# A change to a kernel

A Trainium2 kernel in raw Bass. Each change is traced through the code before it is run; then its result is given, and at the end why.

## The inputs

From the reference program:

~~~python
kernel_name = 'mk_lm_tower_d1_tok_ids768_r4_644d17'
~~~

The reference program's inputs, by name, type and shape:

~~~text
x: int32 [32, 256]
L0_tok_embedding: float32 [8000, 192]
L0_tok_pos_enc: float32 [256, 192]
L0_tok_ln_g: float32 [4, 192]
L0_tok_ln_b: float32 [4, 192]
L0_tok_Win: float32 [4, 384, 192]
L0_tok_b_in: float32 [4, 384]
L0_tok_convw: float32 [4, 192, 4]
L0_tok_convb: float32 [4, 192]
L0_tok_Wd: float32 [4, 192, 192]
L0_tok_bd: float32 [4, 192]
L0_tok_WB: float32 [4, 192, 192]
L0_tok_bB: float32 [4, 192]
L0_tok_WC: float32 [4, 192, 192]
L0_tok_bC: float32 [4, 192]
L0_tok_Wout: float32 [4, 192, 192]
L0_tok_bout: float32 [4, 192]
L0_attn_wq: float32 [192, 192]
L0_attn_bq: float32 [192]
L0_attn_wk: float32 [192, 192]
L0_attn_bk: float32 [192]
L0_attn_wv: float32 [192, 192]
L0_attn_bv: float32 [192]
L0_attn_wo: float32 [192, 192]
L0_attn_bo: float32 [192]
L0_ffn_weight_t: int8 [192, 192]
L0_ffn_bias: float32 [192]
~~~

## The kernel

This version passes the check below. Parts that the changes do not touch are left out, as marked.

~~~python
from contextlib import ExitStack
import numpy as np
import concourse.bass as bass
from concourse import mybir
F32 = mybir.dt.float32
I32 = mybir.dt.int32
U32 = mybir.dt.uint32
BF16 = mybir.dt.bfloat16
ALU = mybir.AluOpType
ACT = mybir.ActivationFunctionType
AX = mybir.AxisListType.X
P = 128
D = 192
HI, LO = 128, 64
S = 256
CT = 4
NV = 12
(V_G, V_B, V_BU, V_BV, V_W0, V_W1, V_W2, V_W3, V_CB, V_BD, V_BB, V_BC) = range(NV)
UV_H, UV_L, UV_V, UV_COLS = 0, 128, 256, 384
Z_H, Z_LC, B_PAD, B_H, C_H, Z_COLS = 0, 128, 256, 448, 576, 704
B_LOW = (B_PAD + 64, B_PAD)
EPS = 1e-5
H, DH = 12, 16
R = 4
HS = 64
AUG = 3 * DH
EFF = 0.02 * 0.01
ROUND = 1.5 * 2.0 ** 23
F32R = mybir.dt.float32r
I8 = mybir.dt.int8
def wait(eng, sem, value):
    if isinstance(value, int) and value <= 0:
        return
    eng.wait_ge(sem, value)
def build(nc, tokens, embedding, pos_enc, w_uv_d, w_z_d, w_o_d, gain_d, vec_d, bout, w_qkv_d, b_qkv_d, w_out_d,
          b_out_d, w_ffn_d, b_ffn_d, rope_d, out):
    L = w_uv_d.shape[1]
    V = embedding.shape[0]
    NT = tokens.shape[0]
    NCH = NT // CT
    ITEMS = L * NCH
    FIRST = 4
    with ExitStack() as ctx:
        def sb(name, shape, dt=F32):
            return ctx.enter_context(nc.sbuf_tensor(name, shape, dt))
        def ps(name):
            return ctx.enter_context(nc.psum_tensor(name, [P, 512], F32))
        def sem(name):
            return ctx.enter_context(nc.semaphore(name))
        vec = sb("vec", [P, L, 2, NV])
        gain = sb("gain", [P, L, 3, 2])
        bo_row = sb("bo_row", [P, L, D])
        pos = sb("pos", [P, 2, D])
        ident = sb("ident", [P, P])
        ones = sb("ones", [P, 1])
        const = sb("const", [P, 3, CT])
        x = sb("x", [P, NT * D])
        w_qkv = sb("w_qkv", [P, 2, 3 * D])
        b_qkv = sb("b_qkv", [P, 3 * D])
        w_out = sb("w_out", [P, 2, D])
        b_out = sb("b_out", [P, D])
        w_ffn_words = sb("w_ffn_words", [P, 2, D // 4], I32)
        w_ffn = sb("w_ffn", [P, 2, D], BF16)
        b_ffn = sb("b_ffn", [P, D])
        rope = sb("rope", [P, 2, 2, 2, R])
        identb = sb("identb", [P, P], BF16)
        identr = sb("identr", [P, P], F32R)
        tok_i = sb("tok_i", [NT, P], I32)
        tok_f = sb("tok_f", [NT, P])
        tok_n = sb("tok_n", [NT, P])
        idx = sb("idx", [P, NT + CT], I32)
        idx4 = sb("idx4", [P, FIRST, CT], I32)
        emb = sb("emb", [P, FIRST, CT * D])
        layers_memory = ctx.enter_context(ExitStack())
        def sa(name, shape, dt=F32):
            return layers_memory.enter_context(nc.sbuf_tensor(name, shape, dt))
# ... lines 77 to 81 left out
        w_z = sa("w_z", [P, 2, 2, Z_COLS], F32R)
        w_z_rest = sa("w_z_rest", [P, 2, 2, Z_COLS], F32R)
        w_o = sa("w_o", [P, L, 2, D])
        stats = sa("stats", [P, CT, 6])
# ... lines 86 to 93 left out
        uc_l = sa("uc_l", [P, 2, S])
        ucr_h = sa("ucr_h", [P, 2, 2 * S], F32R)
        ucr_l = sa("ucr_l", [P, 2, 2 * S], F32R)
        ucr_r = sa("ucr_r", [P, 2, 2 * S], F32R)
        sv_h = sa("sv_h", [P, 2, 2 * S])
# ... lines 99 to 110 left out
        qk_rows = sb("qk_rows", [P, 2, 2, 2 * D])
        parts = sb("parts", [P, 2, 2, 2, H, HS], F32R)
        q_t = sb("q_t", [P, 2, H // 2, S], F32R)
        k_t = sb("k_t", [P, 2, H // 2, S], F32R)
        v_rows = sb("v_rows", [P, 2, 2, D])
        v_aug = sb("v_aug", [P, 2, 2, H, 2 * DH])
        probs = sb("probs", [P, 2, 2, 4 * S])
        mx = sb("mx", [P, 2, 2, H])
        mx_t = sb("mx_t", [H, 2, S], F32R)
        rot = sb("rot", [P, 2, 2 * H, 2, R])
        xn1 = sb("xn1", [P, 2, 2, D])
        h1_t = sb("h1_t", [P, 2 * S])
        o_t = sb("o_t", [P, 3 * S])
        o_sum = sb("o_sum", [P, 2, H])
        o_rows = sb("o_rows", [P, 2, D])
        or_t = sb("or_t", [P, 2 * S])
        xn2 = sb("xn2", [P, 2, D])
        xq = sb("xq", [P, 2, D], BF16)
        xq_t = sb("xq_t", [P, 2 * S], BF16)
        st2 = sb("st2", [P, 4, 6])
        mv2 = sb("mv2", [P, 4, 2])
        lnt2 = sb("lnt2", [P, 3, 4])
        rstd2 = sb("rstd2", [P, 4])
        y_out = sb("y_out", [P, 2, 2, D])
        (B_UH, B_VH, B_UVL, B_ZH, B_ZCL, B_BH, B_BL, B_CH) = [ps(f"bank{i}") for i in range(8)]
        B_T = (B_BH, B_BL, B_CH)
        B_O = (B_UH, B_ZH)
        s_w = sem("s_w")
        s_tok = sem("s_tok")
        s_ident = sem("s_ident")
        s_identr = sem("s_identr")
        s_ones = sem("s_ones")
        s_pad = sem("s_pad")
        s_zero = sem("s_zero")
        s_nbd = sem("s_nbd")
        s_tokstep = sem("s_tokstep")
        s_tokT = sem("s_tokT")
        s_idx = sem("s_idx")
        s_idx4 = sem("s_idx4")
        s_emb = [sem(f"s_emb{k}") for k in range(FIRST)]
        s_pos = sem("s_pos")
        s_wo = sem("s_wo")
        s_layer = [sem(f"s_layer{l}") for l in range(L)]
        gain_spread = sem("gain_spread")
        means_done = sem("means_done")
        w_centred = sem("w_centred")
        w_biased = sem("w_biased")
        w_rounded = sem("w_rounded")
        w_split = sem("w_split")
# ... lines 160 to 176 left out
        uc_ready = sem("uc_ready")
# ... lines 178 to 181 left out
        dh_ready = sem("dh_ready")
        decay_ready = sem("decay_ready")
        b_done = sem("b_done")
        c_done = sem("c_done")
# ... lines 186 to 196 left out
        names = """stats2_done var2_ready ln2_step rstd2_ready xn1_ready t1_done h1_ready qk_done qk_saved roped hi_ready parts_ready v_done v_saved
            v_placed tr_done tr_saved s_done max_done mt_done mt_saved st_done exp_done av_done
            ot_saved or_done o_step o_ready ott_done ott_saved wo_done x1_biased x1_ready xn2_ready
            q_step xq_ready xt_done xt_saved ff_done x2_biased y_ready""".split()
        (stats2_done, var2_ready, ln2_step, rstd2_ready, xn1_ready, t1_done, h1_ready, qk_done, qk_saved, roped, hi_ready, parts_ready, v_done, v_saved,
         v_placed, tr_done, tr_saved, s_done, max_done, mt_done, mt_saved, st_done, exp_done, av_done,
         ot_saved, or_done, o_step, o_ready, ott_done, ott_saved, wo_done, x1_biased, x1_ready, xn2_ready,
         q_step, xq_ready, xt_done, xt_saved, ff_done, x2_biased, y_ready) = [sem(name) for name in names]
        def half(b):
            return slice(b * LO, (b + 1) * LO)
        def tile_of(c, k):
            return bass.ds((c * CT + k) * D, D)
        def steps(eng, step):
            LEAD = 6
# ... lines 211 to 224 left out
        def item(n):
            return (n, n // NCH, n % NCH, n % 2) if 0 <= n < ITEMS else None
        def first_of_layer(it):
            return isinstance(it[0], int) and it[2] == 0
        def ahead(n, k):
            return min(n + k, ITEMS) if isinstance(n, int) else n + k
        PREP_SPREAD, PREP_MEANS, PREP_CENTRE, PREP_ROUND, PREP_SPLIT = 2, 3, 4, 4, 5
        def prepared(l, k, place):
            return l + 1 if k == place and l + 1 < L else None
        SEQ = NT // 2
        LEAD2 = 10
        def steps2(eng, step):
            for m in range(LEAD2):
                step(lambda lag, m=m: m if lag is None else seq(m - lag))
            with eng.Fori(0, (SEQ - LEAD2) // 2) as j:
                for s in range(2):
                    step(lambda lag, s=s, j=j: LEAD2 + s + 2 * j if lag is None else (
                        LEAD2 + s - lag + 2 * j, (LEAD2 + s - lag) % 2))
            for m in range(SEQ, SEQ + 7):
                step(lambda lag, m=m: m if lag is None else seq(m - lag))
        def seq(n):
            return (n, n % 2) if 0 <= n < SEQ else None
        def rows_of(n, k):
            return bass.ds((2 * n + k) * D, D)
        B_S, B_ST, B_OT, B_OT2 = (B_UH, B_VH), (B_UVL, B_ZH), B_BH, B_BL
        B_W = (B_ZCL, B_CH)
        B_H1, B_MT, B_QK, B_OR, B_V, B_OTT, B_FF, B_WO = (
            B_W[1], B_W[0], (B_W[0], B_W[1]), (B_W[1], B_W[0]), B_W[0], B_W[1], B_W[1], B_W[1])
        B_HEADS = [B_W[k] for k in (0, 1, 0, 1, 0, 0)]
        B_XT = B_OT2[:, S:2 * S]
        block = ctx.enter_context(nc.Block())
        @block.sync
        def _(sp):
            sp.dma_start(tok_i[:], tokens).then_inc(s_tok, 16)
            sp.dma_start(pos[:], pos_enc.rearrange("(h p) d -> p h d", p=P)).then_inc(s_pos, 16)
            sp.dma_start(gain[:], gain_d).then_inc(s_w, 16)
            sp.dma_start(vec[:], vec_d).then_inc(s_w, 16)
            def layer_loads(l):
                wait(sp, w_split, 4 * l)
                sp.dma_start(raw_uv[:], w_uv_d[:, l]).then_inc(s_layer[l], 16)
                sp.dma_start(raw_z[:], w_z_d[:, l]).then_inc(s_layer[l], 16)
            layer_loads(0)
            for n in range(2):
                sp.wait_ge(s_emb[n], 16 * CT)
            sp.dma_start(w_o[:], w_o_d).then_inc(s_wo, 16)
            for i in range(L):
                sp.dma_start(bo_row[:, i, :], bout[i:i + 1, :].broadcast_to([P, D])).then_inc(s_wo, 16)
            for k, (lo, hi) in enumerate(((0, P), (P, D))):
                sp.dma_start(w_qkv[0:hi - lo, k, :], w_qkv_d[lo:hi]).then_inc(s_w2, 16)
                sp.dma_start(w_out[0:hi - lo, k, :], w_out_d[lo:hi]).then_inc(s_w2, 16)
# ... lines 275 to 297 left out
        W_LAYER = 16 * 2
        W2_ALL = 16 * 10
        @block.gpsimd
        def _(pool):
# ... lines 302 to 306 left out
            def index(n, c, s):
                e = n if isinstance(n, int) and n < FIRST else s
                if not isinstance(n, int) or n >= FIRST:
                    wait(pool, x_loaded, n - 1)
                    wait(pool, s_idx4, n)
                nc.gpsimd.tensor_copy(idx4[:, e, :], idx[:, bass.ds(c * CT, CT)]).then_inc(s_idx4, 1)
            def gather(n, c, s):
                e = n if isinstance(n, int) and n < FIRST else s
                for k in range(CT):
                    nc.gpsimd.indirect_dma_start(
                        out=emb[:, e, k * D:(k + 1) * D], out_offset=None, in_=embedding,
                        in_offset=bass.IndirectOffsetOnAxis(ap=idx4[:, e, k:k + 1], axis=0)).then_inc(s_emb[e], 16)
# ... lines 319 to 328 left out
            LN = 6
# ... lines 330 to 349 left out
            def bias_rows(it):
                if it is None:
                    return
                n, l, c, s = it
                if n == 0 if isinstance(n, int) else False:
                    pool.wait_ge(s_wo, 16 * (1 + L))
                wait(pool, xs_ready, n + 1)
                wait(pool, uc_ready, n - 1)
                rows = x[:, bass.ds(c * CT * D, CT * D)].rearrange("p (k d) -> p k d", d=D)
                nc.gpsimd.tensor_tensor(rows, rows, bo_row[:, l, :][:, None, :].broadcast_to([P, CT, D]),
                                        ALU.add).then_inc(x_biased, 1)
            inverse_deviation(item(0))
            def step(at, l, k):
                for lag, stage in ((-4, index), (-3, gather)):
                    it = at(lag)
                    if it is not None and it[1] == 0 and (l > 0 or k is None or k - lag >= FIRST):
                        stage(it[0], it[2], it[3])
                inverse_deviation(at(-1))
                bias_rows(at(0))
# ... lines 369 to 371 left out
            nc.gpsimd.memset(parts[:, :, :, :, :, AUG:HS].bitcast(F32), 0.0).then_inc(s_const, 1)
            nc.gpsimd.memset(v_aug[:, :, :, :, DH:2 * DH], 0.0).then_inc(s_const, 1)
            pool.wait_ge(s_const, 2)
            for s in range(2):
                nc.gpsimd.memset(parts[:, s, :, 1, :, AUG:AUG + 1].bitcast(F32), 1.0).then_inc(s_const, 1)
                nc.gpsimd.memset(v_aug[:, s, :, :, DH:DH + 1], 1.0).then_inc(s_const, 1)
            def add_rows(n, bias, sem_):
                r = x[:, bass.ds(n * 2 * D, 2 * D)].rearrange("p (k d) -> p k d", d=D)
                nc.gpsimd.tensor_tensor(r, r, bias[:][:, None, :].broadcast_to([P, 2, D]), ALU.add).then_inc(sem_, 1)
# ... lines 381 to 400 left out
            def step2(at):
                it = at(3)
                if it is not None:
# ... lines 404 to 406 left out
                    nc.gpsimd.tensor_tensor(
                        v_aug[:, s, :, :, 0:DH], v_rows[:, s].rearrange("p k (h d) -> p k h d", d=DH),
                        b_qkv[:, 2 * D:3 * D].rearrange("p (h d) -> p h d", d=DH)[:, None].broadcast_to([P, 2, H, DH]),
                        ALU.add).then_inc(v_placed, 1)
                inverse_deviation2(at(None))
                it = at(1)
                if it is not None:
                    n, s = it
                    for t in range(2):
                        wait(pool, qk_saved, 2 * n + t + 1)
                        wait(pool, roped, 4 * n + 2 * t)
                        w = qk_rows[:, s, t].rearrange("p (h i d) -> p h i d", i=2, d=DH // 2)[:, :, :, 0:R]
                        for i in range(2):
                            nc.gpsimd.tensor_tensor(rot[:, 0, :, i, :], w[:, :, 1 - i, :],
# ... lines 421 to 426 left out
                    for t in range(2):
                        wait(pool, hi_ready, 2 * n + t + 1)
                        for o, at_ in ((0, DH), (1, 2 * DH)):
                            last = nc.gpsimd.tensor_tensor(
                                parts[:, s, t, o, :, at_:at_ + DH],
                                qk_rows[:, s, t, o * D:(o + 1) * D].rearrange("p (h d) -> p h d", d=DH),
                                parts[:, s, t, o, :, 0:DH].bitcast(F32), ALU.subtract)
                        last.then_inc(parts_ready, 1)
                it = at(0)
# ... lines 436 to 444 left out
            steps2(pool, step2)
        @block.tensor
        def _(pe):
            pe.wait_ge(s_ident, 2)
            pe.wait_ge(s_tokstep, 4)
            nc.tensor.transpose(B_ZH[:, 0:NT], tok_n[:], ident[0:NT, 0:NT]).then_inc(s_tokT, 1)
            pe.wait_ge(s_ones, 1)
            pe.wait_ge(s_identr, 1)
            def means(l):
                pe.wait_ge(s_layer[l], W_LAYER)
                pe.wait_ge(gain_spread, 2 * (l + 1))
                nc.tensor.matmul(B_VH[:, 0:UV_COLS], gain_rows[:, 0, :], raw_uv[:, 0, :], start=True, stop=False)
                nc.tensor.matmul(B_VH[:, 0:UV_COLS], gain_rows[0:LO, 1, :], raw_uv[0:LO, 1, :], start=False, stop=True)
                for g in range(3):
                    c = slice(g * P, (g + 1) * P)
                    o = B_VH[:, UV_COLS + g:UV_COLS + g + 1]
                    nc.tensor.matmul(o, raw_uv[:, 0, c], gain[:, l, 0, 1:2], start=True, stop=False)
                    last = nc.tensor.matmul(o, raw_uv[0:LO, 1, c], gain[0:LO, l, 1, 1:2], start=False, stop=True)
                last.then_inc(means_done, 1)
            def uv_product(l, col, out):
                c, s = slice(col, col + HI), l % 2
                passes = ((w_uv[:, s, 0, c], ht[0]), (w_uv[:, s, 1, c], ht[1]), (w_uv[:, s, 2, c], ht[2]),
                          (w_uv_rest[:, s, 0, c], ht[0]), (w_uv_rest[:, s, 1, c], ht[1]))
                for k, (w, r) in enumerate(passes):
                    last = nc.tensor.matmul(out[:], w, r[:], start=(k == 0), stop=(k == len(passes) - 1))
                return last
            def z_product(l, col, b, out):
                c, s = slice(col, col + HI), l % 2
                passes = ((w_z[:, s, 0, c], ucr_h), (w_z[:, s, 1, c], ucr_l), (w_z[:, s, 0, c], ucr_r),
                          (w_z_rest[:, s, 0, c], ucr_h), (w_z_rest[:, s, 1, c], ucr_l))
                for k, (w, r) in enumerate(passes):
                    last = nc.tensor.matmul(out[:], w, r[:, b, :], start=(k == 0), stop=(k == len(passes) - 1))
                return last
            def b_low_product(l, s, out):
                for b in range(2):
                    c, w_s, q = slice(B_LOW[b], B_LOW[b] + HI), l % 2, slice(b * S, (b + 1) * S)
                    passes = ((w_z[:, w_s, 0, c], ucr_h), (w_z[:, w_s, 1, c], ucr_l), (w_z[:, w_s, 0, c], ucr_r),
                              (w_z_rest[:, w_s, 0, c], ucr_h), (w_z_rest[:, w_s, 1, c], ucr_l))
                    for k, (w, r) in enumerate(passes):
                        last = nc.tensor.matmul(out[:, 0:S], w, r[:, s, q], start=(b == 0 and k == 0),
                                                stop=(b == 1 and k == len(passes) - 1))
                return last
            def uv(it, centred):
                if it is None:
                    return
                n, l, c, s = it
                if first_of_layer(it):
                    pe.wait_ge(w_split, 4 * (l + 1))
                wait(pe, ht_ready, n + 1)
                wait(pe, sv_l_ready, n)
                uv_product(l, UV_L, B_UVL).then_inc(ul_done, 1)
                if centred is not None:
                    pe.wait_ge(w_centred, 3 * (centred + 1))
                    pe.wait_ge(w_biased, 2 * centred + 1)
                wait(pe, sv_ready, n)
                uv_product(l, UV_V, B_VH).then_inc(uv_done, 1)
                wait(pe, x_updated, n - 2)
                uv_product(l, UV_H, B_UH).then_inc(uh_done, 1)
            def z_c(it):
                if it is None:
                    return
                n, l, c, s = it
                wait(pe, uc_ready, n + 1)
                wait(pe, x_updated, n - 1)
                z_product(l, Z_H, s, B_ZH).then_inc(zh_done, 1)
                wait(pe, decay_ready, n)
                z_product(l, Z_LC, s, B_ZCL).then_inc(z_done, 1)
            def transposes(it):
                if it is None:
                    return
                n, l, c, s = it
                wait(pe, xs_ready, n + 1)
                wait(pe, inp_step, 2 * (n - 2))
                for g in range(3):
                    if g == 2:
                        wait(pe, hc_step, 2 * (n - 2) - 1)
                    for k in range(CT):
                        last = nc.tensor.transpose(B_T[g][:, k * P:(k + 1) * P].bitcast(F32R),
                                                   xs[:, k, g * P:(g + 1) * P], identr[:])
                last.then_inc(t_done, 1)
            def rows(it):
                if it is None:
                    return
                n, l, c, s = it
                if first_of_layer(it) and l == 0:
                    pe.wait_ge(s_wo, 16 * (1 + L))
                wait(pe, sv_ready, n + 1)
                wait(pe, x_updated, n)
                wait(pe, tap_first_h, ahead(n, 3))
                def out(k, y):
                    return B_O[k // 2][:, 2 * D + k % 2:2 * D + k % 2 + 1] if y else (
                        B_O[k // 2][:, (k % 2) * D:(k % 2 + 1) * D])
                def high(k):
                    return slice(k * P, (k + 1) * P)
                def low(k):
                    return slice((k % 2) * P, (k % 2 + 1) * P)
                for k in range(CT):
                    if k == 2:
                        wait(pe, dh_ready, ahead(n, 2))
                    nc.tensor.matmul(out(k, False), sv_h[:, s, high(k)], w_o[:, l, 0, :], start=(k % 2 == 0), stop=False,
                                     skip_group_check=True)
                wait(pe, hc_step, 2 * (n + 1))
                for k in range(CT):
                    nc.tensor.matmul(out(k, True), hc_h[:, high(k)], ones[:, 0:1], start=False, stop=False,
                                     skip_group_check=True)
                for k in (0, 2, 1, 3):
                    nc.tensor.matmul(out(k, False), sv_l[half(k // 2), s, low(k)], w_o[half(k // 2), l, 1, :],
                                     start=False, stop=True, skip_group_check=True)
                for k in (0, 2, 1, 3):
                    last = nc.tensor.matmul(out(k, True), hc_l[half(k // 2), low(k)], ones[half(k // 2), 0:1],
                                            start=False, stop=True, skip_group_check=True)
                last.then_inc(o_done, 1)
            def b_c(it):
                if it is None:
                    return
                n, l, c, s = it
                wait(pe, ht_ready, ahead(n, 3))
                z_product(l, B_H, s, B_BH)
                b_low_product(l, s, B_BL).then_inc(b_done, 1)
                z_product(l, C_H, s, B_CH).then_inc(c_done, 1)
            means(0)
            def step(at, l, k):
                uv(at(2), prepared(l, k, PREP_CENTRE))
                z_c(at(3))
                transposes(at(1))
                rows(at(4))
                b_c(at(3))
                if (to := prepared(l, k, PREP_MEANS)) is not None:
                    wait(pe, sv_ready, at(2)[0] + 1)
                    means(to)
            steps(pe, step)
            pe.wait_ge(s_w2, W2_ALL)
            pe.wait_ge(s_const, 6)
            def rows_turned(src, dst, idn):
                for k in range(2):
                    nc.tensor.transpose(dst[:, k * P:(k + 1) * P], src[:, k, 0:HI], idn)
                for k in range(2):
                    last = nc.tensor.transpose(dst[0:LO, S + k * P:S + (k + 1) * P], src[:, k, HI:D], idn)
                return last
            def rows_times(turned, k, w, cols, dst):
                nc.tensor.matmul(dst, turned[:, k * P:(k + 1) * P], w[:, 0, cols], start=True, stop=False)
                return nc.tensor.matmul(dst, turned[0:LO, S + k * P:S + (k + 1) * P], w[0:LO, 1, cols],
                                        start=False, stop=True)
            def both_rows_times(turned, w, cols, dst):
                for k in range(2):
                    nc.tensor.matmul(dst[:, k * D:(k + 1) * D], turned[:, k * P:(k + 1) * P], w[:, 0, cols],
                                     start=(k == 0), stop=False, skip_group_check=True)
                for k in range(2):
                    last = nc.tensor.matmul(dst[:, k * D:(k + 1) * D], turned[0:LO, S + k * P:S + (k + 1) * P],
                                            w[0:LO, 1, cols], start=False, stop=True, skip_group_check=True)
                return last
            def turn_heads(it, g):
                if it is None:
                    return
                n, s = it
                wait(pe, parts_ready, 2 * (n + 1))
                for o in range(2):
                    for t in range(2):
                        last = nc.tensor.transpose(B_HEADS[g][:, (2 * o + t) * P:(2 * o + t + 1) * P].bitcast(F32R),
                                                   parts[:, s, t, o, 2 * g:2 * g + 2, :].rearrange("p h d -> p (h d)"),
                                                   identr[:])
                last.then_inc(tr_done, 1)
            def scores(it, g):
                if it is None:
                    return
                n, s = it
                wait(pe, tr_saved, 6 * n + g + 1)
                wait(pe, max_done, 6 * n + g)
                for t in range(2):
                    for j in range(2):
                        q = slice(HS * j, HS * j + HS)
                        last = nc.tensor.matmul(B_S[j][:, t * S:(t + 1) * S], q_t[q, s, g, t * P:(t + 1) * P],
                                                k_t[q, s, g, :], start=True, stop=True)
                last.then_inc(s_done, 1)
            def scores_t(it, g):
                if it is None:
                    return
                n, s = it
                wait(pe, mt_placed[s], 16 * (n - s) + 32)
                wait(pe, exp_done, 6 * n + g)
                for t in range(2):
                    for j in range(2):
                        q = slice(HS * j, HS * j + HS)
                        last = nc.tensor.matmul(B_ST[j][:, t * S:(t + 1) * S], k_t[q, s, g, t * P:(t + 1) * P],
                                                q_t[q, s, g, :], start=True, stop=True)
                last.then_inc(st_done, 1)
            def values(it, p):
                if it is None:
                    return
                n, s = it
                wait(pe, exp_done, 6 * n + 2 * p + 2)
                wait(pe, v_placed, n + 1)
                if p == 0:
                    wait(pe, ot_saved, n)
                bank, c = ((B_OT, 0), (B_OT, S), (B_OT2, 0))[p]
                for t in range(2):
                    for h in range(4):
                        last = nc.tensor.matmul(bank[32 * h:32 * h + 32, c:c + S], v_aug[:, s, t, 4 * p + h, :],
                                                probs[:, (s + p) % 2, h // 2,
                                                      (2 * (h % 2) + t) * S:(2 * (h % 2) + t + 1) * S],
                                                start=(t == 0), stop=(t == 1), skip_group_check=True)
                last.then_inc(av_done, 1)
            def turn_max(it):
                if it is None:
                    return
                n, s = it
                wait(pe, max_done, 6 * (n + 1))
                for t in range(2):
                    last = nc.tensor.transpose(B_MT[0:H, t * P:(t + 1) * P], mx[:, s, t, :], ident[:])
                last.then_inc(mt_done, 1)
            def turn_x1(it):
                if it is None:
                    return
                n, s = it
                wait(pe, xn1_ready, n + 1)
                rows_turned(xn1[:, s], B_H1, ident[:]).then_inc(t1_done, 1)
            def project_qk(it, t):
                if it is None:
                    return
                n, s = it
                wait(pe, h1_ready, n + 1)
                rows_times(h1_t, t, w_qkv, slice(0, 2 * D), B_QK[t][:, 0:2 * D]).then_inc(qk_done, 1)
            def project_v(it):
                if it is None:
                    return
                n, s = it
                both_rows_times(h1_t, w_qkv, slice(2 * D, 3 * D), B_V).then_inc(v_done, 1)
            def turn_back(it, t):
                if it is None:
                    return
                n, s = it
                wait(pe, ot_saved, n + 1)
                for g in range(3):
                    last = nc.tensor.transpose(B_OR[t][:, g * P:(g + 1) * P], o_t[:, g * S + t * P:g * S + (t + 1) * P],
                                               ident[:])
                last.then_inc(or_done, 1)
            def turn_o(it):
                if it is None:
                    return
                n, s = it
                wait(pe, o_ready, 2 * (n + 1))
                rows_turned(o_rows, B_OTT, ident[:]).then_inc(ott_done, 1)
            def project_o(it):
                if it is None:
                    return
                n, s = it
                wait(pe, ott_saved, n + 1)
                both_rows_times(or_t, w_out, slice(0, D), B_WO).then_inc(wo_done, 1)
            def turn_xq(it):
                if it is None:
                    return
                n, s = it
                wait(pe, xq_ready, n + 1)
                rows_turned(xq, B_XT.bitcast(BF16), identb[:]).then_inc(xt_done, 1)
            def feed_forward(it):
                if it is None:
                    return
                n, s = it
                wait(pe, xt_saved, n + 1)
                both_rows_times(xq_t, w_ffn, slice(0, D), B_FF).then_inc(ff_done, 1)
            def emptied(at, lag, sem_, count, add):
                it = at(lag)
                if it is not None:
                    wait(pe, sem_, count * it[0] + add)
# ... lines 709 to 753 left out
        def _(act):
# ... lines 755 to 759 left out
            def round_weights(l):
                s = l % 2
                wait(act, c_done, (l - 1) * NCH)
                act.wait_ge(s_layer[l], W_LAYER)
                for k in range(2):
                    act.activation(w_z[:, s, k, :], raw_z[:, k, :], ACT.Identity).then_inc(w_rounded, 1)
                act.wait_ge(w_centred, 3 * (l + 1))
                for k in range(3):
                    act.activation(w_uv[:, s, k, :], raw_uv[:, k, :], ACT.Identity).then_inc(w_rounded, 1)
            def v(l, part, which):
                return vec[:, l, part, which:which + 1]
            def save_u(it, part):
# ... lines 772 to 781 left out
                else:
                    wait(act, uh_done, n + 1)
                    wait(act, taps, 6 * n - 1)
                    act.activation(u_h[:, :, 3:3 + S], B_UH[:].rearrange("p (b t) -> p b t", b=2), ACT.Identity,
                                   bias=v(l, 0, V_BU)).then_inc(u_saved, 1)
            def first_tap(it, part):
# ... lines 788 to 790 left out
                if part:
                    wait(act, uc_ready, n - 1)
                    wait(act, inp_step, 2 * (n - 1))
                    for b in range(2):
                        last = act.activation(uc_l[half(b), s], B_UVL[0:LO, b * S:(b + 1) * S], ACT.Identity,
                                              scale=v(l, 1, V_W3)[0:LO], bias=v(l, 1, V_CB)[0:LO])
                    last.then_inc(tap_first_l, 1)
                else:
                    act.activation(uc_h[:, s], B_UH[:].rearrange("p (b t) -> p b t", b=2), ACT.Identity,
                                   scale=v(l, 0, V_W3), bias=v(l, 0, V_CB)).then_inc(tap_first_h, 1)
            def decay(it):
                if it is None:
# ... lines 803 to 805 left out
                wait(act, scan_step, 2 * (n - 1))
                act.activation(dc_h[:, s], B_ZH[:].rearrange("p (b t) -> p b t", b=2), ACT.Sigmoid, scale=-1.0,
                               bias=v(l, 0, V_BD)).then_inc(dh_ready, 1)
                wait(act, z_done, n + 1)
                for b in range(2):
                    act.activation(dc_l[half(b), s], B_ZCL[0:LO, b * S:(b + 1) * S], ACT.Sigmoid, scale=-1.0,
                                   bias=v(l, 1, V_BD)[0:LO])
                wait(act, hc_step, 2 * (n - 1))
                for b in range(2):
                    last = act.activation(cb_l[half(b), s], B_ZCL[LO:P, b * S:(b + 1) * S], ACT.Identity,
                                          bias=v(l, 1, V_BC)[LO:P])
                last.then_inc(decay_ready, 1)
            def save_turned(it):
                if it is None:
                    return
                n, l, c, s = it
                wait(act, t_done, n + 1)
                wait(act, uh_done, n)
                for g in range(3):
                    last = act.activation(ht[g][:], B_T[g][:], ACT.Identity)
                last.then_inc(ht_ready, 1)
            def round_rows(it):
                if it is None:
                    return
                n, l, c, s = it
                wait(act, rstd_ready, n + 1)
                wait(act, t_done, n)
                for k in range(CT):
                    last = act.activation(xs[:, k, 0:D], x[:, tile_of(c, k)], ACT.Identity, scale=rstd[:, s, k:k + 1])
                last.then_inc(xs_rounded, 1)
            def round_uc(it):
                if it is None:
                    return
                n, l, c, s = it
                wait(act, taps, 6 * n + 5)
                wait(act, c_done, n - 1)
                for b in range(2):
                    last = act.activation(ucr_l[half(b), s, b * S:(b + 1) * S], uc_l[half(b), s], ACT.Identity)
                last.then_inc(uc_rounded, 1)
                wait(act, taps, 6 * n + 6)
                act.activation(ucr_h[:, s, :], uc_h[:, s].rearrange("p b t -> p (b t)"), ACT.Identity
                               ).then_inc(uc_rounded, 1)
            def gates(it):
                if it is None:
                    return
                n, l, c, s = it
                wait(act, uv_done, n + 1)
                wait(act, o_done, n - 1)
                for b in range(2):
                    last = act.activation(sv_l[half(b), s, :], B_UVL[LO:P, b * S:(b + 1) * S], ACT.Sigmoid,
                                          bias=v(l, 1, V_BV)[LO:P])
                last.then_inc(sv_l_ready, 1)
                act.activation(sv_h[:, s, :], B_VH[:], ACT.Sigmoid, bias=v(l, 0, V_BV)).then_inc(sv_ready, 1)
            round_weights(0)
            def step(at, l, k):
                save_u(at(2), 1)
                first_tap(at(2), 1)
                save_u(at(2), 0)
                first_tap(at(2), 0)
                decay(at(3))
                save_turned(at(1))
                round_rows(at(0))
                round_uc(at(2))
                gates(at(2))
                if (to := prepared(l, k, PREP_ROUND)) is not None:
                    round_weights(to)
            steps(act, step)
            act.wait_ge(s_const, 6)
            act.wait_ge(s_w2, W2_ALL)
            act.activation(w_ffn[:, 0, :], w_ffn_words[:, 0, :].bitcast(I8), ACT.Identity)
            act.activation(w_ffn[0:LO, 1, :], w_ffn_words[0:LO, 1, :].bitcast(I8), ACT.Identity)
            act.activation(identb[:], ident[:], ACT.Identity).then_inc(s_const, 1)
            def turned(src, dst, t_sem, n, done):
                wait(act, t_sem, n + 1)
                act.activation(dst[:, 0:S], src[:, 0:S], ACT.Identity)
                act.activation(dst[0:LO, S:2 * S], src[0:LO, S:2 * S], ACT.Identity).then_inc(done, 1)
            def exps(it, g):
                if it is None:
                    return
                n, s = it
                wait(act, st_done, 6 * n + g + 1)
                wait(act, av_done, 3 * n + g // 2 - 1)
                for j in range(2):
                    last = act.activation(probs[:, (s + g // 2) % 2, g % 2, 2 * j * S:2 * (j + 1) * S], B_ST[j][:], ACT.Exp,
                                          scale=float(DH) ** -0.5)
                last.then_inc(exp_done, 1)
            def save_heads(it, g):
                if it is None:
                    return
                n, s = it
                wait(act, tr_done, 6 * n + g + 1)
                wait(act, st_done, 6 * (n - 2) + g + 1)
                act.activation(q_t[:, s, g, :], B_HEADS[g][:, 0:S], ACT.Identity)
                act.activation(k_t[:, s, g, :], B_HEADS[g][:, S:2 * S], ACT.Identity).then_inc(tr_saved, 1)
            def high_parts(it, t):
                if it is None:
                    return
                n, s = it
                wait(act, roped, 4 * n + 2 * t + 2)
                wait(act, tr_done, 6 * (n - 1))
                for o, at_ in ((0, (0, 2 * DH)), (1, (0, DH))):
                    for a_ in at_:
                        last = act.activation(parts[:, s, t, o, :, a_:a_ + DH],
                                              qk_rows[:, s, t, o * D:(o + 1) * D].rearrange("p (h d) -> p h d", d=DH),
                                              ACT.Identity)
                last.then_inc(hi_ready, 1)
            def save_max(it):
                if it is None:
                    return
                n, s = it
                wait(act, mt_done, n + 1)
                wait(act, mt_placed[s], 16 * (n - s))
                act.activation(mx_t[:, s, :], B_MT[0:H, 0:S], ACT.Identity, scale=-1.0).then_inc(mt_saved, 1)
            def save_o(it):
                if it is None:
                    return
                n, s = it
                wait(act, av_done, 3 * (n + 1))
                act.activation(o_t[:, 0:2 * S], B_OT[:], ACT.Identity)
                act.activation(o_t[:, 2 * S:3 * S], B_OT2[:, 0:S], ACT.Identity).then_inc(ot_saved, 1)
# ... lines 926 to 945 left out
        def _(dve):
# ... lines 947 to 950 left out
            dve.wait_ge(s_tokstep, 1)
            nc.vector.tensor_scalar(tok_n[:], tok_f[:], 0.0, float(V), ALU.is_lt, ALU.mult).then_inc(s_tokstep, 1)
            dve.wait_ge(s_tokstep, 2)
            nc.vector.tensor_tensor(tok_f[:], tok_f[:], tok_n[:], ALU.add).then_inc(s_tokstep, 1)
            dve.wait_ge(s_tokstep, 3)
            nc.vector.tensor_scalar(tok_n[:], tok_f[:], 0.0, float(V - 1), ALU.max, ALU.min).then_inc(s_tokstep, 1)
            nc.vector.memset(idx[:, NT:NT + CT], 0).then_inc(s_idx, 1)
            dve.wait_ge(s_tokT, 1)
            nc.vector.tensor_copy(idx[:, 0:NT], B_ZH[:, 0:NT]).then_inc(s_idx, 1)
            dve.wait_ge(s_w, 32)
            nc.vector.tensor_scalar(vec[:, :, :, V_BD], vec[:, :, :, V_BD], -1.0, None, ALU.mult).then_inc(s_nbd, 1)
            def v(l, part, which):
                return vec[:, l, part, which:which + 1]
            def spread_gain(l):
                wait(dve, means_done, l)
                for k in range(2):
                    nc.vector.tensor_scalar(gain_rows[:, k, :], gain[:, l, k, 0:1].broadcast_to([P, P]), 1.0 / D, None,
                                            ALU.mult).then_inc(gain_spread, 1)
            def centre_weights(l):
                dve.wait_ge(means_done, l + 1)
                for k in range(3):
                    nc.vector.scalar_tensor_tensor(out=raw_uv[:, k, :], in0=raw_uv[:, k, :], scalar=gain[:, l, k, 0:1],
                                                   in1=B_VH[:, 0:UV_COLS], op0=ALU.mult,
                                                   op1=ALU.subtract).then_inc(w_centred, 1)
                whole, low, high = slice(0, P), slice(0, LO), slice(LO, P)
                for part, which, rows, g in ((0, V_BU, whole, 0), (1, V_BU, low, 1), (1, V_BV, high, 1),
                                             (0, V_BV, whole, 2)):
                    b = v(l, part, which)[rows]
                    last = nc.vector.tensor_tensor(b, b, B_VH[rows, UV_COLS + g:UV_COLS + g + 1], ALU.add)
                last.then_inc(w_biased, 1)
                dve.wait_ge(w_biased, 2 * l + 1)
# ... lines 982 to 986 left out
            def split_weights(l):
                s = l % 2
                dve.wait_ge(w_rounded, 5 * (l + 1))
                for k in range(2):
                    nc.vector.tensor_tensor(w_z_rest[:, s, k, :], raw_z[:, k, :], w_z[:, s, k, :].bitcast(F32),
                                            ALU.subtract).then_inc(w_split, 1)
                for k in range(2):
                    nc.vector.tensor_tensor(w_uv_rest[:, s, k, :], raw_uv[:, k, :], w_uv[:, s, k, :].bitcast(F32),
                                            ALU.subtract).then_inc(w_split, 1)
            def place(n, c, s):
                wait(dve, x_loaded, n)
                e = n if isinstance(n, int) and n < FIRST else s
                wait(dve, s_emb[e], 16 * CT if isinstance(n, int) and n < FIRST else 8 * CT * (n - s))
                nc.vector.tensor_tensor(
                    x[:, bass.ds(c * CT * D, CT * D)].rearrange("p (b h d) -> p b (h d)", b=2, h=2),
                    emb[:, e, :].rearrange("p (b h d) -> p b (h d)", b=2, h=2),
                    pos[:].rearrange("p h d -> p (h d)")[:, None, :].broadcast_to([P, 2, 2 * D]),
                    ALU.add).then_inc(x_loaded, 1)
            def rows_there(it):
                if it is None:
                    return
                n, l, c, s = it
                wait(dve, x_loaded, n + 1 if l == 0 else 0)
                wait(dve, x_updated, n - NCH + 1 if l > 0 else 0)
                wait(dve, var_ready, n)
            def statistics(it):
                if it is None:
                    return
                n, l, c, s = it
                for k in range(CT):
                    last = nc.vector.bn_stats(stats[:, k, :], x[:, tile_of(c, k)])
                last.then_inc(stats_done, 1)
            def statistics_there(it):
                if it is None:
                    return
                n, l, c, s = it
                wait(dve, stats_done, n + 1)
                wait(dve, rstd_ready, n)
            def variance(it):
                if it is None:
                    return
                n, l, c, s = it
                for k in range(CT):
                    last = nc.vector.bn_aggr(mv[:, k, :], stats[:, k, :])
                last.then_inc(var_ready, 1)
            def rest_of_rows(it):
                if it is None:
                    return
                n, l, c, s = it
                wait(dve, xs_rounded, n + 1)
                for k in range(CT):
                    last = nc.vector.scalar_tensor_tensor(out=xs[:, k, D:2 * D], in0=x[:, tile_of(c, k)],
                                                          scalar=rstd[:, s, k:k + 1], in1=xs[:, k, 0:D].bitcast(F32),
                                                          op0=ALU.mult, op1=ALU.subtract)
                last.then_inc(xs_ready, 1)
# ... lines 1042 to 1055 left out
            def rest_of_uc(it, part):
# ... lines 1057 to 1060 left out
                if part == 0:
                    nc.vector.tensor_tensor(ucr_r[:, s, :], uc_h[:, s].rearrange("p b t -> p (b t)"),
                                            ucr_h[:, s, :].bitcast(F32), ALU.subtract).then_inc(uc_ready, 1)
                else:
                    for b in range(2):
# ... lines 1066 to 1068 left out
            def recurrence(it):
# ... lines 1070 to 1073 left out
                nc.vector.scalar_tensor_tensor(out=inp_h[:], in0=B_BH[:].rearrange("p (b t) -> p b t", b=2),
                                               scalar=v(l, 0, V_BB), in1=uc_h[:, s], op0=ALU.add,
                                               op1=ALU.mult).then_inc(inp_step, 1)
                nc.vector.scalar_tensor_tensor(out=inp_l[:], in0=B_BL[:, 0:S], scalar=v(l, 1, V_BB), in1=uc_l[:, s],
                                               op0=ALU.add, op1=ALU.mult).then_inc(inp_step, 1)
                wait(dve, inp_step, 2 * n + 1)
                wait(dve, decay_ready, n + 1)
                wait(dve, hc_step, 2 * n)
                for b in range(2):
# ... lines 1083 to 1090 left out
                wait(dve, scan_step, 2 * n + 1)
                nc.vector.scalar_tensor_tensor(out=hc_h[:], in0=B_CH[:], scalar=v(l, 0, V_BC),
                                               in1=hs_h[:].rearrange("p b t -> p (b t)"), op0=ALU.add,
                                               op1=ALU.mult).then_inc(hc_step, 1)
                wait(dve, scan_step, 2 * n + 2)
                nc.vector.tensor_tensor(hc_l[:], cb_l[:, s], hs_l[:], ALU.mult).then_inc(hc_step, 1)
            def save_y(it):
                if it is None:
                    return
                n, l, c, s = it
                wait(dve, o_done, n + 1)
                for b in range(2):
                    last = nc.vector.tensor_copy(ysb[:, s, 2 * b:2 * b + 2], B_O[b][:, 2 * D:2 * D + 2])
                last.then_inc(y_copied, 1)
            def residual(it):
                if it is None:
                    return
                n, l, c, s = it
                wait(dve, x_biased, n + 1)
                wait(dve, y_copied, n + 1)
                for k in (2, 3, 0, 1):
                    xt = x[:, tile_of(c, k)]
                    last = nc.vector.scalar_tensor_tensor(out=xt, in0=B_O[k // 2][:, (k % 2) * D:(k % 2 + 1) * D],
                                                          scalar=ysb[:, s, k:k + 1], in1=xt, op0=ALU.mult, op1=ALU.add)
                last.then_inc(x_updated, 1)
# ... lines 1116 to 1152 left out
            def norm_statistics(first, second):
                for it, k0 in ((first, 0), (second, 2)):
                    if it is not None:
                        for k in range(2):
                            last = nc.vector.bn_stats(st2[:, k0 + k, :], x[:, rows_of(it[0], k)])
                last.then_inc(stats2_done, 1)
            def norm_variances(first, second):
                for it, k0 in ((first, 0), (second, 2)):
                    if it is not None:
                        for k in range(2):
                            last = nc.vector.bn_aggr(mv2[:, k0 + k, :], st2[:, k0 + k, :])
                last.then_inc(var2_ready, 1)
            def norm_rows(m, it, k0, dst, done):
                if it is None:
                    return
                n, s = it
                wait(dve, rstd2_ready, m + 1)
                for k in range(2):
                    last = nc.vector.tensor_scalar(dst[:, k, :], x[:, rows_of(n, k)], mv2[:, k0 + k, 0:1],
                                                   rstd2[:, k0 + k:k0 + k + 1], ALU.subtract, ALU.mult)
                last.then_inc(done, 1)
            def maxima(it, g):
                if it is None:
                    return
                n, s = it
                wait(dve, s_done, 6 * n + g + 1)
                wait(dve, mt_done, n - 1)
                for j in range(2):
                    last = nc.vector.tensor_reduce(mx[:, s, :, j * H // 2 + g], B_S[j][:].rearrange("p (t k) -> p t k", t=2),
                                                   AX, ALU.max)
                last.then_inc(max_done, 1)
            def save_qk(it, t):
                if it is None:
                    return
                n, s = it
                wait(dve, qk_done, 2 * n + t + 1)
                wait(dve, parts_ready, 2 * (n - 1))
                nc.vector.tensor_tensor(qk_rows[:, s, t, :], B_QK[t][:, 0:2 * D], b_qkv[:, 0:2 * D], ALU.add
                                        ).then_inc(qk_saved, 1)
            def save_v(it):
                if it is None:
                    return
                n, s = it
                wait(dve, v_done, n + 1)
                wait(dve, v_placed, n - 1)
                nc.vector.tensor_copy(v_rows[:, s].rearrange("p t d -> p (t d)"), B_V[:, 0:2 * D]).then_inc(v_saved, 1)
            def normalise(it, t):
                if it is None:
                    return
                n, s = it
                wait(dve, or_done, 2 * n + t + 1)
                wait(dve, ott_done, n)
                o = B_OR[t][:, 0:3 * P].rearrange("p (h d) -> p h d", d=2 * DH)
                nc.vector.reciprocal(o_sum[:, t, :], o[:, :, DH]).then_inc(o_step, 1)
                wait(dve, o_step, 2 * n + t + 1)
                nc.vector.tensor_tensor(o_rows[:, t, :].rearrange("p (h d) -> p h d", d=DH), o[:, :, 0:DH],
                                        o_sum[:, t, :][:, :, None].broadcast_to([P, H, DH]), ALU.mult
                                        ).then_inc(o_ready, 1)
            def add_attention(it):
                if it is None:
                    return
                n, s = it
                wait(dve, wo_done, n + 1)
                wait(dve, x1_biased, n + 1)
                r = x[:, bass.ds(n * 2 * D, 2 * D)]
                nc.vector.tensor_tensor(r, B_WO[:, 0:2 * D], r, ALU.add).then_inc(x1_ready, 1)
            def quantise(it, k):
# ... lines 1220 to 1225 left out
                elif k == 1:
                    wait(dve, q_step, 2 * n + 1)
                    nc.vector.tensor_scalar(xn2[:], xn2[:], ROUND - 128.0, ROUND + 127.0, ALU.max, ALU.min
                                            ).then_inc(q_step, 1)
                else:
# ... lines 1231 to 1233 left out
            def finish(it):
                if it is None:
                    return
                n, s = it
                wait(dve, ff_done, n + 1)
                wait(dve, x2_biased, n + 1)
                wait(dve, s_out[s], 8 * (n - s))
                nc.vector.scalar_tensor_tensor(out=y_out[:, s].rearrange("p k d -> p (k d)"), in0=B_FF[:, 0:2 * D],
                                               scalar=EFF, in1=x[:, bass.ds(n * 2 * D, 2 * D)], op0=ALU.mult,
                                               op1=ALU.add).then_inc(y_ready, 1)
# ... lines 1244 to 1281 left out
def rope_table():
    timescale = np.float32(10000.0) ** (np.float32(2.0) * np.arange(R, dtype=np.float32) / np.float32(DH))
    angle = (np.arange(S, dtype=np.float32)[:, None] / timescale[None, :]).reshape(2, P, R).transpose(1, 0, 2)
    cos, sin = np.cos(angle), np.sin(angle)
    return np.stack([np.stack([cos, cos], axis=2), np.stack([-sin, sin], axis=2)], axis=1).astype(np.float32)
def kernel(**inputs):
# ... lines 1288 to 1293 left out
    def columns(m, order):
        mats = [m[k][:, :HI] if high else m[k][:, HI:] for k, high in order]
        return _np.concatenate(mats, axis=1).transpose(2, 0, 1)
# ... lines 1297 to 1323 left out
    args = [nc.dram_tensor(k, a.shape, _mybir.dt.from_np(a.dtype), kind="ExternalInput").ap() for k, a in arrays.items()]
    out = nc.dram_tensor("out_dram", g["x"].shape + (D,), _mybir.dt.float32, kind="ExternalOutput").ap()
# ... lines 1326 to 1329 left out
~~~

## The check

Each version is built for the chip and then run in the instruction-level simulator with its race detector on. The run must end, and the outputs must be finite and agree with the reference within bounds. A version can fail by a data race, a semaphore race, a deadlock, NaN or inf, wrong values, a read of memory that it has not written, or a refusal by the build. The simulator fills memory that was never written with NaN and refuses most reads of bytes that still belong to an earlier tile.

## Change 1, to the kernel above

~~~diff
--- before.py
+++ after.py
@@ -468,12 +468,18 @@
                 for k, (w, r) in enumerate(passes):
                     last = nc.tensor.matmul(out[:], w, r[:], start=(k == 0), stop=(k == len(passes) - 1))
                 return last
+            def z_rest_product(l, col, s, out):
+                for b in range(2):
+                    q = slice(b * S, (b + 1) * S)
+                    nc.tensor.matmul(out[:, q], w_z_rest[half(b), l % 2, 1, col:col + HI], ucr_l[half(b), s, q],
+                                     start=(b == 0), stop=False, skip_group_check=True)
             def z_product(l, col, b, out):
                 c, s = slice(col, col + HI), l % 2
                 passes = ((w_z[:, s, 0, c], ucr_h), (w_z[:, s, 1, c], ucr_l), (w_z[:, s, 0, c], ucr_r),
-                          (w_z_rest[:, s, 0, c], ucr_h), (w_z_rest[:, s, 1, c], ucr_l))
+                          (w_z_rest[:, s, 0, c], ucr_h))
                 for k, (w, r) in enumerate(passes):
-                    last = nc.tensor.matmul(out[:], w, r[:, b, :], start=(k == 0), stop=(k == len(passes) - 1))
+                    last = nc.tensor.matmul(out[:], w, r[:, b, :], start=False, stop=(k == len(passes) - 1),
+                                            skip_group_check=True)
                 return last
             def b_low_product(l, s, out):
                 for b in range(2):
@@ -506,8 +512,10 @@
                 n, l, c, s = it
                 wait(pe, uc_ready, n + 1)
                 wait(pe, x_updated, n - 1)
+                wait(pe, decay_ready, n)
+                z_rest_product(l, Z_H, s, B_ZH)
+                z_rest_product(l, Z_LC, s, B_ZCL)
                 z_product(l, Z_H, s, B_ZH).then_inc(zh_done, 1)
-                wait(pe, decay_ready, n)
                 z_product(l, Z_LC, s, B_ZCL).then_inc(z_done, 1)
             def transposes(it):
                 if it is None:
@@ -559,6 +567,8 @@
                     return
                 n, l, c, s = it
                 wait(pe, ht_ready, ahead(n, 3))
+                z_rest_product(l, B_H, s, B_BH)
+                z_rest_product(l, C_H, s, B_CH)
                 z_product(l, B_H, s, B_BH)
                 b_low_product(l, s, B_BL).then_inc(b_done, 1)
                 z_product(l, C_H, s, B_CH).then_inc(c_done, 1)
~~~

### Trace

1. The diff, hunk by hunk.
 - Hunk 1a adds `z_rest_product`. For b = 0, 1 it issues a matmul with stationary `w_z_rest[half(b), l % 2, 1, col:col + HI]` (64 partitions × 128 columns) and moving `ucr_l[half(b), s, q]` (64 × 256), into `out[:, q]`. Flags are start on b = 0 only, stop False.
 - Hunk 1b drops the fifth pass (`w_z_rest` part 1 with `ucr_l`) from `z_product`, and every remaining pass gets `start=False`.
 - Hunk 2, in `z_c`: `wait(pe, decay_ready, n)` moves ahead of all products. Two rest products are issued into B_ZH and B_ZCL before the two `z_product` calls.
 - Hunk 3, in `b_c`: rest products into B_BH and B_CH follow the `ht_ready` wait.

2. Algebra of hunk 1. The old pass contracted all 128 partitions of `w_z_rest[:, s, 1, c]` with `ucr_l[:, s, :]`. `round_uc` writes only `ucr_l[half(b), s, b*S:(b+1)*S]`: partitions 0-63 on columns 0-255 and 64-127 on columns 256-511. The old full-width product agrees with the new one if the other two blocks are zero. What the other two blocks hold is not printed; the passing code still multiplies those blocks in the retained `ucr_l` pass, so NaN there would already have shown. The new pair reads only blocks that `round_uc` writes. Values agree up to summation order if those two blocks are zero.

3. Accumulation bits. Does losing `start=True` in `z_product` leave stale data? For B_ZH the b = 0 matmul writes 128 output partitions, so all four quadrants are covered, and its start clears the whole 2 KiB bank's bits. It overwrites columns 0-255. b = 1 finds clear bits on columns 256-511 and overwrites. The four passes then add on all 512. B_ZCL, B_BH and B_CH get the same opening, and `b_low_product` keeps its own start on B_BL. The only printed callers of `z_product` are these four, each preceded by its rest product. The group closes on the bit rule.

4. Waits in `z_c`. Item 0: `uc_ready >= 1`, the other two skipped. Item 1: `uc_ready >= 2`, `decay_ready >= 1`. Item 7: `uc_ready >= 8`, `x_updated >= 6`, `decay_ready >= 7`. Could the earlier `decay_ready` wait close a cycle? `decay` of item 6 needs the zh and z products of item 6, issued one step earlier, and `z_done`; its scan and hc waits concern item 5 and earlier. None needs item 7's zh product. No deadlock appears; part of `decay` is left out.

5. Bank reuse in `z_c`. B_ZH last held `rows` of item n-2, consumed by `save_y` and `residual`; `x_updated >= n-1` covers both. B_ZCL last held item n-1, read by ScalarE in `decay` and released by `decay_ready >= n`, now ahead of both rest products. Closed.

6. Bank reuse in `b_c`. PE's transposes of item n+2 (at(1) beside at(3)) fill B_BH, B_BL and B_CH. ScalarE reads them in `save_turned`, then `ht_ready` reaches n+3, which is `ahead(n, 3)`. The C_H rest product is earlier than before but still behind this wait. The previous `hc_h` read of B_CH precedes those transposes through `hc_step`. Closed.

7. Operand producers. `uc_ready >= n+1` gates the high rest part and other reads; is `ucr_l` itself rounded by then? `rest_of_uc` is partly left out, but the retained pass with `ucr_l` relies on the same gate. On ScalarE `ucr_l` is also rounded before `ucr_h`, and the printed `ucr_r` subtraction consumes `ucr_h`. `w_z_rest` is gated by `w_split >= 4*(l+1)` in `uv`. Slot reuse: `round_uc` waits `c_done >= n-1`, and the rest products precede C_H's increment. Matmuls complete in program order, so this still covers them. Start partitions 0 and 64 with 64 rows are legal row positions.

8. Neighbours of the added matmuls on the PE. The b = 0 matmul occupies array rows 0-63, the b = 1 matmul rows 64-127: two different row tiles. Both write `out`, one bank: B_ZH columns 0-255 and then 256-511, all 128 partitions. Does TensorE queue order keep them apart? The Trainium skill's page "TensorE: Matmul & The Clock Gate" says matmuls on distinct row groups run concurrently, starting about 4 ns apart, with only start and end order kept. With 256 columns each, they overlap for nearly the whole stream.

9. Do disjoint columns help? The Trainium skill's page "PSUM — Partial Sum Buffer" states that different row tiles may not access the same bank at the same time, that software must synchronise them, and that two such writes into one bank × quadrant raise `PSUM_COLLISION`, at 4 or more fp32 columns. A different address in the same bank does not help. Nothing stands between b = 0 and b = 1: no semaphore and no full-height matmul. The suspicion stays open.

10. Comparison with the neighbouring half-height products. `rows` walks `for k in (0, 2, 1, 3)`: row tile 0 always writes `B_O[0]` and row tile 1 always writes `B_O[1]`. `scores` and `scores_t` send j = 0 to one bank and j = 1 to another. The half-height matmuls of `both_rows_times` use rows 0-63 only. `values` splits by column tile. Each keeps one bank per row tile; `z_rest_product` puts two row tiles in one bank.

11. Repetition. The first occurrence is `z_c` of item 0: B_ZH b = 0 then b = 1. The same pair recurs in B_ZCL, then in B_BH and B_CH, for every item up to ITEMS-1. The transition from B_ZH b = 1 to B_ZCL b = 0 changes bank and is harmless; the following `z_product` uses all rows and so shares rows with both.

12. Weighing. Arithmetic, bits, semaphores and slot reuse close. The remaining fault is the unordered pair of row tiles in one PSUM bank, met at the first `z_c` on every schedule. The forecast is a PSUM bank conflict reported as a race. The remaining doubt is whether the detector models TensorE against itself.

Verdict before the run: it fails with a data race (chance of passing: 14 in 100).

### Result

The version failed with a data race.

~~~text
PsumBankConflict: PSUM bank conflict (core 0): PE WRITE(bank3) and the earlier PE WRITE(bank3) both use PSUM bank 3, partitions 0-31, and nothing orders them: the earlier instruction is PE instruction #64 and engine PE is only synchronized with PE instructions through #48. PSUM collision: two Tensor Engine matmuls from different row tiles (stationary operands at SBUF partitions 0 and 64, tiling mode 64x128) write the same PSUM bank quadrant (partitions 0-127 and 0-127) without ordering. The PE array runs different row tiles of one tiling mode concurrently; on trn2 this is NRT error 1004 (PSUM_COLLISION) at 4 or more fp32 columns per matmul and silently wrong sums at 1-2 columns.
Prior Instruction I-2203 :  PE Matmult wait:S[uc_ready]>=1 out=[dt.float32@bank3_set:[[512, 128], [1, 256]]] in=[dt.float32r@ucr_l_set:[[1024, 64], [1, 256]], dt.float32r@w_z_rest_set+704:[[2816, 64], [1, 128]]] start_tensor_calc=True stop_tensor_calc=False tile_size=(64, 128) tile_position=(0, 0) 
Current Instruction I-2204 :  PE Matmult out=[dt.float32@bank3_set+256:[[512, 128], [1, 256]]] in=[dt.float32r@ucr_l_set+65792:[[1024, 64], [1, 256]], dt.float32r@w_z_rest_set+180928:[[2816, 64], [1, 128]]] start_tensor_calc=False stop_tensor_calc=False tile_size=(64, 128) tile_position=(64, 0) 
~~~

## Trying a fix

Steps 8 and 9 found it: I-2203 (PE #64, rows from partition 0) and I-2204 (rows from 64) both write bank 3, B_ZH, while PE is synchronised only through #48. A completion wait between the halves is needed, in all four banks.

~~~diff
--- before.py
+++ after.py
@@ -182,4 +182,5 @@
         dh_ready = sem("dh_ready")
         decay_ready = sem("decay_ready")
+        rest_step = sem("rest_step")
         b_done = sem("b_done")
         c_done = sem("c_done")
@@ -469,9 +470,15 @@
                     last = nc.tensor.matmul(out[:], w, r[:], start=(k == 0), stop=(k == len(passes) - 1))
                 return last
-            def z_rest_product(l, col, s, out):
+            def z_rest_products(n, l, s, turn, pairs):
                 for b in range(2):
                     q = slice(b * S, (b + 1) * S)
-                    nc.tensor.matmul(out[:, q], w_z_rest[half(b), l % 2, 1, col:col + HI], ucr_l[half(b), s, q],
-                                     start=(b == 0), stop=False, skip_group_check=True)
+                    if b == 1:
+                        wait(pe, rest_step, 2 * n + turn)
+                    for col, out in pairs:
+                        last = nc.tensor.matmul(out[:, q], w_z_rest[half(b), l % 2, 1, col:col + HI],
+                                                ucr_l[half(b), s, q], start=(b == 0), stop=False,
+                                                skip_group_check=True)
+                    if b == 0:
+                        last.then_inc(rest_step, 1)
             def z_product(l, col, b, out):
                 c, s = slice(col, col + HI), l % 2
@@ -514,6 +521,5 @@
                 wait(pe, x_updated, n - 1)
                 wait(pe, decay_ready, n)
-                z_rest_product(l, Z_H, s, B_ZH)
-                z_rest_product(l, Z_LC, s, B_ZCL)
+                z_rest_products(n, l, s, 1, ((Z_H, B_ZH), (Z_LC, B_ZCL)))
                 z_product(l, Z_H, s, B_ZH).then_inc(zh_done, 1)
                 z_product(l, Z_LC, s, B_ZCL).then_inc(z_done, 1)
@@ -568,6 +574,5 @@
                 n, l, c, s = it
                 wait(pe, ht_ready, ahead(n, 3))
-                z_rest_product(l, B_H, s, B_BH)
-                z_rest_product(l, C_H, s, B_CH)
+                z_rest_products(n, l, s, 2, ((B_H, B_BH), (C_H, B_CH)))
                 z_product(l, B_H, s, B_BH)
                 b_low_product(l, s, B_BL).then_inc(b_done, 1)
~~~

Each pair of banks gets its partition-0 halves first; the second matmul's increment, with matmuls completing in order, covers both before the partition-64 halves start. Counts are 2n+1 in z_c and 2n+2 in b_c, and each later increment follows the wait. The counted increment is already queued, so no cycle arises. Reuse by the next item is behind x_updated, decay_ready or ht_ready. The remaining risks are the added semaphore and left-out lines, both small. Chance of passing: 88 in 100.

The patched version passed the check.

The run confirms that a completion wait between the halves is enough in all four banks; the patched version was not run on a chip. The patch cures the fault and keeps the half-height products. It gives up the overlap of the two row tiles, and holds each second half for both banks of its pair, though its own bank would do. Moving `decay_ready` ahead was not tested alone.

## Why change 1 failed

The deciding rule is in the Trainium skill's PSUM page: different row tiles must not write one bank × quadrant at once, and software has to synchronise them. Before the change the fifth pass, `(w_z_rest[:, s, 1, c], ucr_l)`, spanned all 128 rows, so these products had no half-height pair. A chip would be harmed too: that page reports error 1004 measured at 4 or more fp32 columns per matmul, and each of these has 256.

The trace in hindsight. Steps 8 and 9 decided it, and step 11 named the reported place.

Step 4 is loose in one count: the scan and hc waits "concern item 5 and earlier". For item 6 both are `2 * (n - 1)` = 10, two increments per item, so they reach only item 4 and earlier; its deadlock conclusion stands, and the patched version ended with the early `decay_ready` wait in place.

Step 6 and the try name `ht_ready` for the reuse of B_BH and B_CH, but the last two items have no transposes of item n+2 beside them. There the `hc_step` wait in `rows` of item n-1, issued before `b_c` of item n, covers the reuse.

Step 2 leaned on the assumption that the other two blocks are zero and on the passing code, step 4 on parts of `decay`, and step 7 on the left-out part of `rest_of_uc`; the patched version's pass found no fault there. That pass shows agreement within bounds only. It does not show that the two dropped blocks of `ucr_l` are zero, so step 2's "Values agree up to summation order" stays unproved. The first result settles step 12's doubt: the detector does compare TensorE with itself.

To carry over. When a full-height matmul is split into halves whose stationary operands start at different SBUF partitions, check which PSUM bank each half writes. Two row tiles of one tiling mode can collide in one bank × quadrant even on disjoint columns and in queue order, unless something orders the second after the first has completed, as a wait on its completion does.
